# A change to a kernel

A Trainium2 kernel in raw Bass. Each change is traced through the code before it is run; then its result is given, and at the end why.

## The inputs

From the reference program:

~~~python
kernel_name = 'mk_decoder_preln_d1_seqx_r4_7ee32b'
~~~

The reference program's inputs, by name, type and shape:

~~~text
x: float32 [8, 512, 256]
ctx_1024: float32 [8, 512, 256]
L0_attn_Wq: float32 [16, 256, 16]
L0_attn_bq: float32 [16, 16]
L0_attn_Wk: float32 [16, 256, 16]
L0_attn_bk: float32 [16, 16]
L0_attn_Wv: float32 [16, 256, 16]
L0_attn_bv: float32 [16, 16]
L0_attn_Wo: float32 [256, 256]
L0_attn_bo: float32 [256]
L0_xattn_Wq: float32 [256, 256]
L0_xattn_bq: float32 [256]
L0_xattn_Wk: float32 [256, 256]
L0_xattn_bk: float32 [256]
L0_xattn_Wv: float32 [256, 256]
L0_xattn_bv: float32 [256]
L0_ffn_ln1_scale: float32 [256]
L0_ffn_ln1_shift: float32 [256]
L0_ffn_wq: float32 [256, 256]
L0_ffn_wk: float32 [256, 256]
L0_ffn_wv: float32 [256, 256]
L0_ffn_wo: float32 [256, 256]
L0_ffn_bo: float32 [256]
L0_ffn_ln2_scale: float32 [256]
L0_ffn_ln2_shift: float32 [256]
L0_ffn_gate_w: float32 [256, 8]
L0_ffn_w1: float32 [8, 256, 512]
L0_ffn_w2: float32 [8, 256, 512]
L0_ffn_w3: float32 [8, 512, 256]
~~~

## The kernel

This version passes the check below. Parts that the changes do not touch are left out, as marked.

~~~python
from contextlib import ExitStack
import concourse.bass as bass
from concourse import mybir
ALU = mybir.AluOpType
ACT = mybir.ActivationFunctionType
AX_X = mybir.AxisListType.X
F32 = mybir.dt.float32
BF16 = mybir.dt.bfloat16
I32 = mybir.dt.int32
U32 = mybir.dt.uint32
P = 128
NSEQ = 8
SEQ = 512
D = 256
KC = D // P
TT = SEQ // P
NT = NSEQ * TT
H = 16
DK = D // H
HG = 4
NG = H // HG
EPS = 1e-5
MASKED = -1e30
E_N = 8
HID = 512
HC = HID // P
MT = (2 * NSEQ * SEQ + E_N * (P - 1)) // P
REGION = NT * P + P
PAD_TILE = E_N * REGION
PLACE, WEIGHT = D, D + 1
ROW = D + 2
# ... lines 32 to 37 left out
PRO, FIRST, MID, LAST, DRAIN = -1, 0, 1, NSEQ - 1, NSEQ
# ... lines 39 to 47 left out
    at = {PRO: -1, FIRST: 0, MID: 1, LAST: NSEQ - 1, DRAIN: NSEQ}[kind] + off
# ... lines 49 to 52 left out
    def count(self, kind, bank, upto=None):
# ... lines 54 to 67 left out
        first = pro + self.count(FIRST, bank)
# ... lines 69 to 72 left out
QROWS = (0, 0, 0, 1, 1, 2)
KROWS = (0, 1, 2, 0, 1, 0)
SROWS = len(QROWS) * DK
MROWS = SROWS + 3
# ... lines 77 to 82 left out
PT_OFF = [HG * sum(SEQ - P * j for j in range(t)) for t in range(TT + 1)]
PV_AT = {1: 0, 4: 1, 7: 2, 9: 3}
VCOLS = 32
# ... lines 86 to 118 left out
def attention_phase(nc, consts, x_sb, name, w, x_dram=None, y_sb=None):
    first = x_dram is not None
# ... lines 121 to 123 left out
    with ExitStack() as ctx:
        def sb(n, shape, dt=F32):
            return ctx.enter_context(nc.sbuf_tensor(f"{name}_{n}", shape, dt))
        def sem(n):
            return ctx.enter_context(nc.semaphore(f"{name}_{n}"))
# ... lines 129 to 134 left out
            ln_scale, ln_shift = sb("ln_scale", [P, KC]), sb("ln_shift", [P, KC])
# ... lines 136 to 144 left out
        k_rows = [sb(f"k_rows{g}", [MROWS, HG, SEQ], BF16) for g in range(NG)]
# ... lines 146 to 148 left out
        max_parts = sb("max_parts", [P, P])
        max_rows = sb("max_rows", [3 * HG * TT, P], BF16)
        probs = [sb(f"probs{i}", [P, PT_OFF[TT]]) for i in range(2)]
        values = [sb(f"values{i}", [P, TT, H, VCOLS]) for i in range(2)]
# ... lines 153 to 155 left out
        ctx_t = sb("ctx_t", [P, KC, SEQ])
        row_ps = [ctx.enter_context(nc.psum_tensor(f"{name}_row{i}", [P, SEQ], F32)) for i in range(ROW_BANKS)]
        key_ps = [ctx.enter_context(nc.psum_tensor(f"{name}_key{i}", [P, SEQ], F32)) for i in range(2)]
        ctx_ps = ctx.enter_context(nc.psum_tensor(f"{name}_ctx", [P, SEQ], F32))
# ... lines 160 to 166 stand in the diff
        rows_in = [sem(f"rows_in{g}") for g in range(NG)]
        row_scores, row_max = sem("row_scores"), sem("row_max")
        max_steps, max_out = sem("max_steps"), [sem(f"max_out{i}") for i in range(2)]
        max_in = [sem(f"max_in{g}") for g in range(NG)]
        key_scores, exp_done, mask_done = sem("key_scores"), sem("exp_done"), sem("mask_done")
        pv_done, ctx_out, sums_done = sem("pv_done"), sem("ctx_out"), sem("sums_done")
        LN_ALL = 4 if first else 8
        W_ALL = 16 * (11 if first else 7)
        passed = {e: sem(f"passed_{e}") for e in ("sp", "dve", "pool")}
# ... lines 176 to 189 left out
        def late_hooks(c, kind, g, at, lag, flush=True):
            if lag <= at < NU:
                yield from hooks(c, kind, g, at - lag)
            if at == (NU - 1 if flush else NU):
                for step in range(NU - lag, NU):
                    yield from hooks(c, kind, g, step)
        def tiles(c):
            return bass.ds(c * TT, TT)
# ... lines 198 to 203 stand in the diff
                        for kc in range(KC):
                            sp.dma_start(dst[:, kc, :].rearrange("p (h k) -> p h k", h=H),
                                         src[:, kc * P:(kc + 1) * P, :].rearrange("h p k -> p h k")).then_inc(weights_in, 16)
                    for src, dst in ((w["bq"], bq), (w["bk"], bk)):
                        sp.dma_start(dst[:], src.rearrange("(c g) k -> (g k) c", c=KC),
                                     allow_slow_non_contiguous=True).then_inc(weights_in, 16)
                    sp.dma_start(bv_row[:], w["bv"].rearrange("(o h) k -> o (h k)", o=1).to_broadcast([P, D])).then_inc(weights_in, 16)
                else:
                    for src, dst in ((w["wq"], wq), (w["wk"], wk), (w["wv"], wv)):
                        sp.dma_start(dst[:], src.rearrange("(c p) n -> p c n", p=P)).then_inc(weights_in, 16)
                    for src, dst in ((w["ln_scale"], ln_scale), (w["ln_shift"], ln_shift)):
# ... lines 215 to 223 stand in the diff
                def load_rows(c, g, parity):
                    wait_apart(sp, parts_out[parity], (c - parity) * 32 + 64, passed["sp"])
                    wait(sp, key_scores, ((c - 1) * NG + (g + 1)) * NU)
                    for rows, order, j0 in ((q_rows, QROWS, 0), (k_rows, KROWS, 2)):
                        src = part_dram[parity, j0 + g // 2]
                        for r, part in enumerate(order):
                            sp.dma_start(rows[g][r * DK:(r + 1) * DK, :, :],
                                         src[part, (g % 2) * 64:(g % 2) * 64 + 64, :].rearrange("(h d) t -> d h t", h=HG)
# ... lines 232 to 238 stand in the diff
                        for step in range(NU):
                            for job, b, bank, turn in hooks(c, kind, g, step):
# ... lines 241 to 257 left out
                each_body(sp, body)
                for mg in range(NG):
# ... lines 260 to 266 stand in the diff
                    out = row_ps[u % ROW_BANKS]
                    if u == 0:
                        pe.wait_ge(rows_in[g], (c + 1) * (16 * 2 * len(QROWS)))
                    wait(pe, row_max, row_before(u, c * NG + g))
# ... lines 271 to 301 left out
                def product(out, lhs, rhs, sem_=None):
                    for kc in range(KC):
                        mm = pe.matmul(out, lhs(kc), rhs(kc), start=(kc == 0), stop=(kc == KC - 1), skip_group_check=True)
# ... lines 305 to 310 stand in the diff
                                rows_unit(*row, step)
                            if key:
# ... lines 313 to 349 left out
                                                lambda kc: wo[:, kc, :], full if t == 1 else None)
# ... lines 351 to 357 stand in the diff
                    n = SEQ - kt * P
                    if u == 0:
                        wait(act, pv_done, c * NG + (g - 1))
                    act.wait_ge(key_scores, (c * NG + g) * NU + (u + 1))
                    at = PT_OFF[kt] + heads[0] * n
                    act.activation(probs[g % 2][:, at:at + len(heads) * n], key_ps[(u + g) % 2][:, 0:len(heads) * n],
                                   ACT.Exp, scale=DK ** -0.5).then_inc(exp_done, 1)
                def body(c, kind, parity):
                    for g, row, key, pvg in slots(c, kind):
# ... lines 367 to 400 left out
                        if pvg:
                            pc, pg = pvg
                            act.wait_ge(pv_done, pc * NG + (pg + 1))
                            act.activation(ctx_raw[:], ctx_ps[:], ACT.Copy).then_inc(ctx_out, 1)
# ... lines 405 to 418 stand in the diff
                        ins = dve.bn_stats(stats[:, t, :], src(t))
                    ins.then_inc(ln_steps, 1)
                    wait_apart(dve, ln_steps, base + 1, passed["dve"])
                    for t in range(TT):
                        ins = dve.bn_aggr(mv[:, t, :], stats[:, t, :])
                    ins.then_inc(ln_steps, 1)
                    dve.wait_ge(ln_steps, base + 2)
                    dve.tensor_scalar(var_eps[:], mv[:, :, 1], EPS, None, ALU.add).then_inc(ln_steps, 1)
                def ln_apply(b, n, src, dst):
                    dve.wait_ge(rstd_done, b * (LN_ALL // 4) + (n + 1))
# ... lines 429 to 446 left out
                def max_to_parts(b, g):
# ... lines 448 to 459 left out
                    dve.tensor_copy(max_parts[:, m:2 * m], max_bf[:])
# ... lines 461 to 466 stand in the diff
                                n = (qt + 1) * P
                                dve.wait_ge(row_scores, (c * NG + g) * NU + (step + 1))
# ... lines 469 to 477 left out
                            for job, b, bank, turn in hooks(c, kind, g, step):
# ... lines 479 to 506 left out
                                elif job in ("wo0", "wo1"):
# ... lines 508 to 510 left out
                                    xs = x_sb[:, bass.ds(b * TT + 2 * k, 2), :]
                                    src = misc_ps[bank][:].rearrange("p (t n) -> p t n", t=2)
                                    if first:
                                        dve.tensor_tensor(xs, src, xs, ALU.add).then_inc(misc_free[bank], 1)
                                    else:
                                        ys = y_sb[:, bass.ds(b * TT + 2 * k, 2), :]
                                        dve.tensor_tensor(ys, src, ys, ALU.add).then_inc(misc_free[bank], 1)
                                        dve.wait_ge(misc_free[bank], turn + 1)
                                        dve.tensor_tensor(xs, ys, xs, ALU.add)
# ... lines 520 to 528 stand in the diff
                                for kt in range(TT):
                                    if step == KEY_DONE[kt] - 1:
                                        wait_apart(pool, exp_done, (kc_ * NG + kg) * NU + KEY_DONE[kt], passed["pool"])
                                        p = probs[kg % 2][:, PT_OFF[kt]:PT_OFF[kt + 1]].rearrange("p (h n) -> p h n", h=HG)[:, :, 0:P]
                                        pool.affine_select(out=p, in_=p, compare_op=ALU.is_ge, fill=0.0, base=0,
                                                           pattern=[[0, HG], [1, P]], channel_multiplier=-1).then_inc(mask_done, 1)
                            for job, b, bank, turn in hooks(c, kind, g, step):
                                n_ln = LN_ALL // 4
                                if job == "norm1":
                                    pool.wait_ge(ln_steps, b * LN_ALL + 3)
# ... lines 539 to 552 left out
def make_constants(nc, ctx):
# ... lines 554 to 557 left out
    filled = ctx.enter_context(nc.semaphore("filled"))
    with nc.Block() as block:
        @block.gpsimd
        def _(pool):
            pool.memset(minus_half[:], -0.5)
            pool.memset(ident[:], 0.0)
            pool.memset(ident_bf[:], 0.0)
            pool.memset(neg_mask[:], 0.0).then_inc(filled, 1)
            pool.wait_ge(filled, 1)
            for t in (ident, ident_bf):
                pool.affine_select(out=t[:], in_=t[:], compare_op=ALU.not_equal, fill=1.0, base=0,
                                   pattern=[[-1, P]], channel_multiplier=1)
            pool.affine_select(out=neg_mask[:], in_=neg_mask[:], compare_op=ALU.is_ge, fill=MASKED, base=0,
                               pattern=[[0, HG], [-1, P]], channel_multiplier=1).then_inc(filled, 1)
# ... lines 572 to 581 left out
CROSS_TURNS = Turns(CROSS_HOOKS)
CROSS_STEPS = 3
def cross_phase(nc, consts, x_sb, w, ctx_dram):
    ident, minus_half = consts["ident"], consts["minus_half"]
    with ExitStack() as ctx:
        def sb(n, shape, dt=F32):
            return ctx.enter_context(nc.sbuf_tensor(f"cross_{n}", shape, dt))
        def psum(n):
            return [ctx.enter_context(nc.psum_tensor(f"cross_{n}{i}", [P, SEQ], F32)) for i in range(2)]
        def sem(n):
            return ctx.enter_context(nc.semaphore(f"cross_{n}"))
# ... lines 593 to 602 left out
        values = [sb(f"values{i}", [P, TT, D]) for i in range(2)]
# ... lines 604 to 608 left out
        weights_in, w_full, w_ready = sem("weights_in"), sem("w_full"), sem("w_ready")
        ctx_loaded = [sem(f"ctx_loaded{i}") for i in range(2)]
        ln_steps, rstd_done = sem("ln_steps"), sem("rstd_done")
# ... lines 612 to 614 left out
        passed = sem("passed")
        W_ALL = 6 * 16
# ... lines 617 to 627 left out
        with nc.Block() as block:
            @block.sync
            def _(sp):
                for src, dst in zip((w["wq"], w["wk"], w["wv"]), w_rows):
                    sp.dma_start(dst[:], src.rearrange("(c p) n -> p c n", p=P)).then_inc(weights_in, 16)
                for src, dst in ((w["bq"], bq), (w["bk"], bk)):
                    sp.dma_start(dst[:], src.rearrange("(c p) -> p c", p=P),
                                 allow_slow_non_contiguous=True).then_inc(weights_in, 16)
                sp.dma_start(bv_row[:], w["bv"].rearrange("(o n) -> o n", o=1).to_broadcast([P, D])).then_inc(weights_in, 16)
                sp.dma_start(ctx_in_sb[0][:], ctx_dram[0].rearrange("(t p) d -> p t d", p=P)).then_inc(ctx_loaded[0], 16)
                sp.dma_start(ctx_in_sb[1][:], ctx_dram[1].rearrange("(t p) d -> p t d", p=P)).then_inc(ctx_loaded[1], 16)
                mid_turns = CROSS_TURNS.count(MID, 1)
                at = CROSS_TURNS.before(-1, PRO, "ct1") + 1
                sp.wait_ge(misc_free[1], at)
                sp.dma_start(ctx_in_sb[0][:], ctx_dram[2].rearrange("(t p) d -> p t d", p=P)).then_inc(ctx_loaded[0], 16)
                at = CROSS_TURNS.before(0, FIRST, "ct1") + 1
                sp.wait_ge(misc_free[1], at)
                sp.dma_start(ctx_in_sb[1][:], ctx_dram[3].rearrange("(t p) d -> p t d", p=P)).then_inc(ctx_loaded[1], 16)
                with sp.Fori(0, (NSEQ - 4) // 2) as i:
                    for k in range(2):
                        sp.wait_ge(misc_free[1], i * (2 * mid_turns) + (at + (k + 1) * mid_turns))
                        sp.dma_start(ctx_in_sb[k][:], ctx_dram[bass.ds(i * 2 + (4 + k), 1), :, :].rearrange("o (t p) d -> p (o t) d", p=P)
                                     ).then_inc(ctx_loaded[k], 16)
# ... lines 651 to 746 left out
            def _(dve):
                dve.wait_ge(weights_in, W_ALL)
                def body(c, kind, parity):
                    for qt, score, turn_, out_ in slots(c, kind):
# ... lines 751 to 766 left out
                        for step in range(CROSS_STEPS):
                            for job, b, bank, turn in hooks(c, kind, qt, step):
# ... lines 769 to 784 left out
                                elif job[0] == "v":
                                    k = int(job[-1])
                                    dve.wait_ge(misc_full[bank], turn + 1)
                                    dve.tensor_tensor(values[1 - parity][:, 2 * k:2 * k + 2, :], misc_ps[bank][:].rearrange("p (t n) -> p t n", t=2),
                                                      bv_row[:].unsqueeze(1).to_broadcast([P, 2, D]), ALU.add).then_inc(misc_free[bank], 1)
                each_body(dve, body)
            @block.gpsimd
            def _(pool):
                def body(c, kind, parity):
                    if runs(kind, 1):
                        b = c + 1
# ... lines 796 to 802 stand in the diff
    tile_expert, tile_row = keep("tile_expert", [1, MT + 1], I32), keep("tile_row", [1, MT + 1], I32)
    ln_scale, ln_shift = keep("ln_scale", [P, KC]), keep("ln_shift", [P, KC])
    with ExitStack() as inner:
        def sb(n, shape, dt=F32):
            return inner.enter_context(nc.sbuf_tensor(f"route_{n}", shape, dt))
        def sem(n):
            return inner.enter_context(nc.semaphore(f"route_{n}"))
        def psum(n):
            return inner.enter_context(nc.psum_tensor(f"route_{n}", [P, SEQ], F32))
# ... lines 812 to 814 left out
        rows = [[sb(f"rows{i}{k}", [P, TT, ROW]) for k in range(2)] for i in range(2)]
# ... lines 816 to 820 left out
        base, picked = sb("base", [P, TT, E_N]), sb("picked", [P, TT, 2, E_N])
        row_f = sb("row_f", [P, TT, 2])
        row_of = [sb(f"row_of{i}", [P, TT, 2], U32) for i in range(2)]
# ... lines 824 to 833 stand in the diff
        gate_ps = [psum(f"gate{i}") for i in range(2)]
        count_ps = psum("count")
        loaded, made, set_up = sem("loaded"), sem("made"), sem("set_up")
        ln_steps, rstd_done, copied = sem("ln_steps"), sem("rstd_done"), sem("copied")
        turned, ht_done, gated = sem("turned"), sem("ht_done"), sem("gated")
        steps, diff_done, chosen_done, counted, ratio_done, rows_done = (
# ... lines 840 to 847 stand in the diff
            @block.sync
            def _(sp):
                sp.dma_start(gate[:], w["gate_w"].rearrange("(c p) n -> p c n", p=P)).then_inc(loaded, 16)
                for src, dst in ((w["ln2_scale"], ln_scale), (w["ln2_shift"], ln_shift)):
                    sp.dma_start(dst[:], src.rearrange("(c p) -> p c", p=P), allow_slow_non_contiguous=True).then_inc(loaded, 16)
                for name, dst, chunks in weights["parts"]:
# ... lines 854 to 867 stand in the diff
                                   pattern=[[1, P]], channel_multiplier=-1).then_inc(made, 1)
                pool.memset(ones_bf[:], 1.0)
# ... lines 870 to 876 stand in the diff
                        pool.tensor_tensor(rstd[:], var_eps[:], minus_half[:].to_broadcast([P, TT]), ALU.pow).then_inc(rstd_done, 1)
                    if runs(kind, 0):
                        pool.wait_ge(rows_done, c + 1)
                        wait_apart(pool, copied, c + 1, passed_pool)
                        for t in range(TT):
                            for k in range(2):
# ... lines 883 to 893 stand in the diff
            def _(pe):
                pe.wait_ge(loaded, 48)
                pe.wait_ge(made, 4)
# ... lines 897 to 922 left out
            def _(act):
                act.wait_ge(loaded, 48)
                def body(c, kind, parity):
                    if runs(kind, 0):
                        act.wait_ge(diff_done, c + 1)
                        act.activation(ratio[:], diff[:], ACT.Exp).then_inc(ratio_done, 1)
                    if runs(kind, 1):
                        b, i = c + 1, 1 - parity
                        act.wait_ge(turned, b + 1)
                        for kc in range(KC):
                            ins = act.activation(ht[i][:, kc, :], turn_ps[i][kc][:], ACT.Identity, scale=ln_scale[:, kc:kc + 1],
                                                 bias=ln_shift[:, kc:kc + 1])
                        ins.then_inc(ht_done, 1)
                        act.activation(rows[i][1][:, :, 0:D], rows[i][0][:, :, 0:D], ACT.Copy).then_inc(copied, 1)
                each_body(act, body)
            @block.vector
# ... lines 939 to 945 stand in the diff
                dve.wait_ge(set_up, 2)
                def body(c, kind, parity):
                    if runs(kind, 1):
                        b = c + 1
                        for t in range(TT):
                            ins = dve.bn_stats(stats[:, t, :], y_sb[:, b * TT + t, :])
                        ins.then_inc(ln_steps, 1)
                        wait_apart(dve, ln_steps, b * 4 + 1, passed)
# ... lines 954 to 958 left out
                    if runs(kind, 0):
                        step = 0
                        def done(ins, apart=False):
                            nonlocal step
                            step += 1
                            ins.then_inc(steps, 1)
                            if apart:
                                wait_apart(dve, steps, c * STEPS + step, passed)
                            else:
                                dve.wait_ge(steps, c * STEPS + step)
# ... lines 969 to 978 left out
                        for k in range(2):
                            ins = dve.tensor_tensor(one_hot[:, :, k, :], iota_e[:].unsqueeze(1).to_broadcast([P, TT, E_N]),
                                                    expert_of[:, :, k:k + 1].to_broadcast([P, TT, E_N]), ALU.is_equal)
                        done(ins)
                        dve.tensor_tensor(chosen[:], one_hot[:, :, 0, :], one_hot[:, :, 1, :], ALU.add).then_inc(chosen_done, 1)
                        dve.wait_ge(ratio_done, c + 1)
                        done(dve.tensor_scalar(denom[:], ratio[:], 1.0, None, ALU.add))
                        weight = [rows[parity][k][:, :, WEIGHT] for k in range(2)]
# ... lines 987 to 993 stand in the diff
                                               next_row[parity][:].unsqueeze(1).to_broadcast([P, TT, E_N]), ALU.add))
                        for k in range(2):
                            ins = dve.tensor_tensor(picked[:, :, k, :], one_hot[:, :, k, :], base[:], ALU.mult)
                        done(ins)
                        dve.tensor_reduce(row_f[:], picked[:], AX_X, ALU.add).then_inc(rowf_done, 1)
# ... lines 999 to 1001 left out
                    if runs(kind, 1):
                        b, i = c + 1, 1 - parity
                        wait(dve, scattered[i], (b - i) * (TT * 16))
                        dve.wait_ge(rstd_done, b + 1)
                        for t in range(TT):
                            ins = dve.tensor_scalar(rows[i][0][:, t, 0:D], y_sb[:, b * TT + t, :], mv[:, t, 0:1], rstd[:, t:t + 1], ALU.subtract, ALU.mult)
                        ins.then_inc(ln_steps, 1)
                each_body(dve, body)
                dve.wait_ge(steps, NSEQ * STEPS)
                step = NSEQ * STEPS
                def done(ins):
                    nonlocal step
# ... lines 1014 to 1021 stand in the diff
                shift = P.bit_length() - 1
                done(dve.tensor_scalar(padded_i[:], padded_i[:], shift, None, ALU.logical_shift_right))
                done(dve.tensor_copy(n_tiles[:], padded_i[:]))
                done(dve.tensor_tensor_scan(tiles_upto[:], ones[:], n_tiles[:], 0.0, ALU.mult, ALU.add))
# ... lines 1026 to 1030 left out
                done(dve.scalar_tensor_tensor(out=tile_f[:], in0=iota_t[:], scalar=float(P), in1=tile_f[:], op0=ALU.mult, op1=ALU.add))
                done(dve.tensor_scalar(tile_f[:], tile_f[:], float(PAD_TILE), None, ALU.min))
                done(dve.tensor_copy(tile_row[:], tile_f[:]))
                done(dve.tensor_reduce(tile_f[:], passed_tile[:], AX_X, ALU.add))
# ... lines 1035 to 1041 stand in the diff
        def sb(n, shape, dt=F32):
            return [ctx.enter_context(nc.sbuf_tensor(f"expert_{n}{i}", shape, dt)) for i in range(2)]
        def psum(n, count):
            return [ctx.enter_context(nc.psum_tensor(f"expert_{n}{i}", [P, HID], F32)) for i in range(count)]
        def sem(n):
            return ctx.enter_context(nc.semaphore(f"expert_{n}"))
        meta = sb("meta", [P, ROW - D])
        rows, rows_t = sb("rows", [P, D]), sb("rows_t", [P, KC, P])
        silu, hidden, hidden_t, result = sb("silu", [P, HID]), sb("hidden", [P, HID]), sb("hidden_t", [P, HC, P]), sb("result", [P, D])
        turn_ps, a_ps, b_ps, ht_ps, out_ps = psum("turn", 1), psum("a", 2), psum("b", 2), psum("ht", 1), psum("out", 2)
        passed = sem("passed")
# ... lines 1053 to 1056 left out
        stored = [sem(f"stored{i}") for i in range(2)]
# ... lines 1058 to 1071 left out
        with nc.Block() as block:
# ... lines 1073 to 1095 left out
            @block.gpsimd
            def _(pool):
                def scatter(j, k):
# ... lines 1099 to 1106 stand in the diff
                    for k in range(2):
                        scatter(i * 2 + (2 + k), k)
                scatter(MT - 1, 0)
                pool.wait_ge(stored[0], (MT // 2 + 1) * 16)
                pool.wait_ge(stored[1], MT // 2 * 16)
            @block.tensor
            def _(pe):
                pe.wait_ge(weights["in"], 3 * E_N * 16)
# ... lines 1115 to 1146 left out
            def _(act):
                def step(j, k):
                    turn, hid, out = parts(j)
                    if out is not None:
                        act.wait_ge(ht_full, out + 1)
                        act.activation(hidden_t[k][:].rearrange("p c n -> p (c n)"), ht_ps[0][:], ACT.Copy).then_inc(ht_done, 1)
                    if turn is not None:
                        act.wait_ge(turned, turn + 1)
                        for kc in range(KC):
                            ins = act.activation(rows_t[k][:, kc, :], turn_ps[0][:, kc * P:(kc + 1) * P], ACT.Identity,
                                                 scale=ln_scale[:, kc:kc + 1], bias=ln_shift[:, kc:kc + 1])
                        ins.then_inc(rows_t_done, 1)
                    if hid is not None:
                        act.wait_ge(a_done, hid + 1)
                        act.activation(silu[1 - k][:], a_ps[1 - k][:], ACT.Silu).then_inc(silu_done, 1)
                each_step(act, step)
            @block.vector
            def _(dve):
                def step(j, k):
                    turn, hid, out = parts(j)
                    if hid is not None:
                        h = 1 - k
                        dve.wait_ge(silu_done, hid + 1)
                        dve.wait_ge(b_done, hid + 1)
                        dve.tensor_tensor(hidden[h][:], b_ps[h][:], silu[h][:], ALU.mult).then_inc(hidden_done, 1)
                    if out is not None:
                        dve.wait_ge(out_full, out + 1)
                        wait(dve, stored[k], (out - k) * 8)
# ... lines 1175 to 1215 stand in the diff
        cross_phase(nc, consts, x_sb, {n: a["L0_xattn_" + m] for n, m in dict(
            wq="Wq", wk="Wk", wv="Wv", bq="bq", bk="bk", bv="bv").items()}, a["ctx_1024"])
        with ExitStack() as moe:
            y_sb = moe.enter_context(nc.sbuf_tensor("y_sb", [P, NT, D], F32))
            attention_phase(nc, consts, x_sb, "ffn", {n: a["L0_ffn_" + m] for n, m in dict(
                wq="wq", wk="wk", wv="wv", wo="wo", bo="bo", ln_scale="ln1_scale", ln_shift="ln1_shift").items()}, y_sb=y_sb)
            w1, w2 = (moe.enter_context(nc.sbuf_tensor(n, [P, E_N, KC, HID], F32)) for n in ("w1_sb", "w2_sb"))
            w3 = moe.enter_context(nc.sbuf_tensor("w3_sb", [P, E_N, HC, D], F32))
# ... lines 1224 to 1232 stand in the diff
def kernel(**inputs):
    import numpy as _np
# ... lines 1235 to 1247 left out
~~~

## The check

Each version is built for the chip and then run in the instruction-level simulator with its race detector on. The run must end, and the outputs must be finite and agree with the reference within bounds. A version can fail by a data race, a semaphore race, a deadlock, NaN or inf, wrong values, a read of memory that it has not written, or a refusal by the build. The simulator fills memory that was never written with NaN and refuses most reads of bytes that still belong to an earlier tile.

## Change 1, to the kernel above

~~~diff
--- before.py
+++ after.py
@@ -160,7 +160,7 @@
         misc_ps = [ctx.enter_context(nc.psum_tensor(f"{name}_misc{i}", [P, SEQ], F32)) for i in range(2)]
         weights_in = sem("weights_in")
         x_in = [sem(f"x_in{i}") for i in range(2)]
-        setup_done = sem("setup_done")
+        setup_done, ones_done = sem("setup_done"), sem("ones_done")
         ln_steps, rstd_done, resid_done = sem("ln_steps"), sem("rstd_done"), sem("resid_done")
         proj_done, split_done, low_done = sem("proj_done"), sem("split_done"), sem("low_done")
         parts_out = [sem(f"parts_out{i}") for i in range(2)]
@@ -198,6 +198,12 @@
         with nc.Block() as block:
             @block.sync
             def _(sp):
+                def load_x(c, parity):
+                    sp.dma_start(x_sb[:, tiles(c), :],
+                                 x_dram[bass.ds(c, 1), :, :].rearrange("o (t p) d -> p (o t) d", p=P)).then_inc(x_in[parity], 16)
+                if first:
+                    load_x(0, 0)
+                    load_x(1, 1)
                 sp.dma_start(wo[:], w["wo"].rearrange("(c p) n -> p c n", p=P)).then_inc(weights_in, 16)
                 if first:
                     for src, dst in ((w["wq"], wq), (w["wk"], wk), (w["wv"], wv)):
@@ -215,9 +221,6 @@
                         sp.dma_start(dst[:], src.rearrange("(c p) -> p c", p=P),
                                      allow_slow_non_contiguous=True).then_inc(weights_in, 16)
                 sp.dma_start(bo_row[:], w["bo"].rearrange("(o n) -> o n", o=1).to_broadcast([P, D])).then_inc(weights_in, 16)
-                def load_x(c, parity):
-                    sp.dma_start(x_sb[:, tiles(c), :],
-                                 x_dram[bass.ds(c, 1), :, :].rearrange("o (t p) d -> p (o t) d", p=P)).then_inc(x_in[parity], 16)
                 def store_parts(c, j, parity):
                     sp.wait_ge(low_done, c * 4 + (j + 1))
                     sp.dma_start(part_dram[parity, j].rearrange("s p t -> p s t"), parts[j][:]).then_inc(parts_out[parity], 16)
@@ -232,7 +235,7 @@
                                          ).then_inc(rows_in[g], 16)
                 def body(c, kind, parity):
                     if first and kind in (PRO, FIRST):
-                        for b in range(4) if kind == PRO else range(4, NSEQ):
+                        for b in range(2, 4) if kind == PRO else range(4, NSEQ):
                             wait(sp, x_in[b % 2], b // 2 * 16)
                             load_x(b, b % 2)
                     for g, row, key, pv in slots(c, kind):
@@ -260,7 +263,6 @@
                     sp.wait_ge(max_in[mg], 16 * NSEQ)
             @block.tensor
             def _(pe):
-                pe.wait_ge(setup_done, 1)
                 def rows_unit(c, g, u):
                     qt, heads = ROW_UNITS[u]
                     n = (qt + 1) * P
@@ -305,6 +307,9 @@
                     if sem_ is not None:
                         mm.then_inc(sem_, 1)
                 def body(c, kind, parity):
+                    if kind == FIRST:
+                        pe.wait_ge(setup_done, 1)
+                        pe.wait_ge(ones_done, NG)
                     for g, row, key, pvg in slots(c, kind):
                         for step in range(NU):
                             if row:
@@ -351,7 +356,6 @@
                 each_body(pe, body)
             @block.scalar
             def _(act):
-                act.wait_ge(setup_done, 1)
                 act.wait_ge(weights_in, W_ALL)
                 def exp_unit(c, g, u):
                     kt, heads = KEY_UNITS[u]
@@ -405,14 +409,6 @@
                 each_body(act, body)
             @block.vector
             def _(dve):
-                for g in range(NG):
-                    dve.memset(k_rows[g][SROWS:MROWS, :, :], 1.0)
-                for i in range(2):
-                    dve.memset(values[i][:, :, :, DK:DK + 1], 1.0)
-                    dve.memset(values[i][:, :, :, DK + 1:VCOLS], 0.0)
-                dve.memset(max_parts[:], 0.0).then_inc(setup_done, 1)
-                dve.wait_ge(setup_done, 1)
-                dve.wait_ge(weights_in, W_ALL)
                 def ln_stats(b, n, src):
                     base = b * LN_ALL + n * 4
                     for t in range(TT):
@@ -461,6 +457,13 @@
                     dve.tensor_tensor(max_parts[:, 2 * m:3 * m], max_rest[:], max_bf[:], ALU.subtract).then_inc(max_steps, 1)
                 def body(c, kind, parity):
                     for g, row, key, pvg in slots(c, kind):
+                        if kind == PRO and g == 1:
+                            for i in range(2):
+                                dve.memset(values[i][:, :, :, DK:DK + 1], 1.0)
+                                dve.memset(values[i][:, :, :, DK + 1:VCOLS], 0.0)
+                            dve.memset(max_parts[:], 0.0).then_inc(setup_done, 1)
+                            dve.wait_ge(setup_done, 1)
+                            dve.wait_ge(weights_in, W_ALL)
                         for step in range(NU):
                             if row:
                                 qt, heads = ROW_UNITS[step]
@@ -520,9 +523,14 @@
                 each_body(dve, body)
             @block.gpsimd
             def _(pool):
-                pool.wait_ge(weights_in, W_ALL)
                 def body(c, kind, parity):
                     for g, row, key, pvg in slots(c, kind):
+                        if kind == PRO and g == 1:
+                            pool.wait_ge(rstd_done, LN_ALL // 4)
+                            for n, rows in enumerate(k_rows):
+                                pool.memset(rows[SROWS:MROWS, :, :], 1.0).then_inc(ones_done, 1)
+                                pool.wait_ge(ones_done, n + 1)
+                            pool.wait_ge(weights_in, W_ALL)
                         for step in range(NU):
                             if key:
                                 kc_, kg = key
@@ -796,7 +804,7 @@
                         pool.wait_ge(ln_steps, b * 4 + 3)
                         pool.tensor_tensor(rstd[:], var_eps[:], minus_half[:].to_broadcast([P, TT]), ALU.pow).then_inc(rstd_done, 1)
                 each_body(pool, body)
-def routing_phase(nc, ctx, consts, y_sb, w, sorted_dram, weights):
+def routing_phase(nc, ctx, consts, x_sb, y_sb, w, sorted_dram, result_dram, weights):
     ident, minus_half = consts["ident"], consts["minus_half"]
     def keep(n, shape, dt=F32):
         return ctx.enter_context(nc.sbuf_tensor(f"moe_{n}", shape, dt))
@@ -824,10 +832,9 @@
         next_row = [sb(f"next_row{i}", [P, E_N]) for i in range(2)]
         iota_i, iota_e = sb("iota_i", [P, E_N], I32), sb("iota_e", [P, E_N])
         iota_ti, iota_t = sb("iota_ti", [1, MT + 1], I32), sb("iota_t", [1, MT + 1])
-        iota_pi, iota_p = sb("iota_pi", [P, 1], I32), sb("iota_p", [P, 1])
-        place = sb("place", [P, NT, 2], I32)
+        place = sb("place", [P, NT], I32)
         before_bf, ones_bf, ones = sb("before_bf", [P, P], BF16), sb("ones_bf", [P, P], BF16), sb("ones", [P, E_N])
-        pad_row, pad_at, pad_f = sb("pad_row", [P, ROW]), sb("pad_at", [P, E_N], U32), sb("pad_f", [P, E_N])
+        pad_row, pad_at = sb("pad_row", [P, ROW]), sb("pad_at", [1, E_N], I32)
         padded, padded_i, n_tiles, tiles_upto = sb("padded", [P, E_N]), sb("padded_i", [P, E_N], I32), sb("n_tiles", [P, E_N]), sb("tiles_upto", [P, E_N])
         passed_tile, skipped, tile_f = sb("passed_tile", [1, MT + 1, E_N]), sb("skipped", [1, MT + 1, E_N]), sb("tile_f", [1, MT + 1])
         turn_ps = [[psum(f"turn{i}{k}") for k in range(2)] for i in range(2)]
@@ -840,8 +847,8 @@
             sem(n) for n in ("steps", "diff_done", "chosen_done", "counted", "ratio_done", "rows_done"))
         rowf_done = sem("rowf_done")
         scattered = [sem(f"scattered{i}") for i in range(2)]
-        pads_done, padded_out, passed = sem("pads_done"), sem("padded_out"), sem("passed")
-        pads_out, passed_pool = sem("pads_out"), sem("passed_pool")
+        pads_done, rows_out, passed = sem("pads_done"), sem("rows_out"), sem("passed")
+        passed_pool = sem("passed_pool")
         MADE_ALL = 5
         STEPS = 9
         with nc.Block() as block:
@@ -854,14 +861,21 @@
                     for e in range(E_N):
                         sp.dma_start(dst[:, e], w[name][e].rearrange("(c p) n -> p c n", p=P)).then_inc(weights["in"], 16)
                 sp.wait_ge(set_up, 2)
-                sp.dma_start(sorted_dram[PAD_TILE:PAD_TILE + P, :], pad_row[:]).then_inc(padded_out, 16)
-                sp.wait_ge(padded_out, 16)
+                sp.dma_start(sorted_dram[PAD_TILE:PAD_TILE + P, :], pad_row[:]).then_inc(rows_out, 16)
+                sp.dma_start(result_dram[NT * P:(NT + 1) * P, :], pad_row[:, 0:D]).then_inc(rows_out, 16)
+                for c in range(NSEQ):
+                    sp.dma_start(result_dram[c * SEQ:(c + 1) * SEQ, :].rearrange("(t p) d -> p t d", p=P),
+                                 x_sb[:, c * TT:(c + 1) * TT, :]).then_inc(rows_out, 16)
+                sp.wait_ge(pads_done, 1)
+                for e in range(E_N):
+                    at = sp.value_load(pad_at[0:1, e:e + 1], min_val=0, max_val=PAD_TILE - P)
+                    sp.dma_start(sorted_dram[bass.ds(at, P), :], pad_row[:]).then_inc(rows_out, 16)
+                sp.wait_ge(rows_out, (2 + NSEQ + E_N) * 16)
             @block.gpsimd
             def _(pool):
                 pool.iota(iota_i[:], pattern=[[1, E_N]], base=0, channel_multiplier=0)
                 pool.iota(iota_ti[:], pattern=[[1, MT + 1]], base=0, channel_multiplier=0)
-                pool.iota(iota_pi[:], pattern=[[0, 1]], base=0, channel_multiplier=1)
-                pool.iota(place[:], pattern=[[P, NT], [NT * P, 2]], base=0, channel_multiplier=1).then_inc(made, 1)
+                pool.iota(place[:], pattern=[[P, NT]], base=0, channel_multiplier=1).then_inc(made, 1)
                 pool.memset(before_bf[:], 1.0).then_inc(made, 1)
                 pool.wait_ge(made, 2)
                 pool.affine_select(out=before_bf[:], in_=before_bf[:], compare_op=ALU.is_ge, fill=0.0, base=-1,
@@ -870,7 +884,7 @@
                 pool.memset(ones[:], 1.0)
                 pool.memset(pad_row[:], 0.0).then_inc(made, 1)
                 pool.wait_ge(made, 4)
-                pool.iota(pad_row[:, PLACE:PLACE + 1].bitcast(I32), pattern=[[0, 1]], base=2 * NT * P, channel_multiplier=1).then_inc(made, 1)
+                pool.iota(pad_row[:, PLACE:PLACE + 1].bitcast(I32), pattern=[[0, 1]], base=NT * P, channel_multiplier=1).then_inc(made, 1)
                 def body(c, kind, parity):
                     if runs(kind, 1):
                         pool.wait_ge(ln_steps, c * 4 + 7)
@@ -883,11 +897,6 @@
                                 pool.indirect_dma_start(out=sorted_dram, out_offset=bass.IndirectOffsetOnAxis(ap=row_of[parity][:, t, k:k + 1], axis=0),
                                                         in_=rows[parity][k][:, t, :], in_offset=None).then_inc(scattered[parity], 16)
                 each_body(pool, body)
-                pool.wait_ge(pads_done, 1)
-                for e in range(E_N):
-                    pool.indirect_dma_start(out=sorted_dram, out_offset=bass.IndirectOffsetOnAxis(ap=pad_at[:, e:e + 1], axis=0),
-                                            in_=pad_row[:], in_offset=None).then_inc(pads_out, 16)
-                pool.wait_ge(pads_out, E_N * 16)
                 for i in range(2):
                     pool.wait_ge(scattered[i], NSEQ // 2 * 2 * TT * 16)
             @block.tensor
@@ -939,7 +948,6 @@
             def _(dve):
                 dve.wait_ge(made, MADE_ALL)
                 dve.tensor_copy(iota_t[:], iota_ti[:])
-                dve.tensor_copy(iota_p[:], iota_pi[:])
                 dve.tensor_copy(iota_e[:], iota_i[:]).then_inc(set_up, 1)
                 dve.wait_ge(set_up, 1)
                 dve.tensor_scalar(next_row[0][:], iota_e[:], float(REGION), None, ALU.mult).then_inc(set_up, 1)
@@ -987,7 +995,7 @@
                         done(dve.reciprocal(weight[0], denom[:]))
                         dve.tensor_tensor(weight[1], weight[0], ratio[:], ALU.mult)
                         for k in range(2):
-                            dve.tensor_copy(rows[parity][k][:, :, PLACE].bitcast(I32), place[:, bass.ds(c * TT, TT), k])
+                            dve.tensor_copy(rows[parity][k][:, :, PLACE].bitcast(I32), place[:, bass.ds(c * TT, TT)])
                         dve.wait_ge(counted, c + 1)
                         dve.tensor_tensor(next_row[1 - parity][:], count_ps[:, TT * E_N:(TT + 1) * E_N], next_row[parity][:], ALU.add)
                         done(dve.tensor_tensor(base[:], count_ps[:, 0:TT * E_N].rearrange("p (t e) -> p t e", t=TT),
@@ -1014,8 +1022,7 @@
                     step += 1
                     ins.then_inc(steps, 1)
                     dve.wait_ge(steps, step)
-                done(dve.tensor_tensor(pad_f[:], next_row[0][:], iota_p[:].to_broadcast([P, E_N]), ALU.add))
-                dve.tensor_copy(pad_at[:], pad_f[:]).then_inc(pads_done, 1)
+                dve.tensor_copy(pad_at[:], next_row[0][0:1, :]).then_inc(pads_done, 1)
                 done(dve.scalar_tensor_tensor(out=padded[:], in0=iota_e[:], scalar=-float(REGION), in1=next_row[0][:], op0=ALU.mult, op1=ALU.add))
                 done(dve.tensor_scalar(padded[:], padded[:], float(P - 1), None, ALU.add))
                 done(dve.tensor_copy(padded_i[:], padded[:]))
@@ -1035,7 +1042,7 @@
                 done(dve.tensor_scalar(tile_f[:], tile_f[:], float(E_N - 1), None, ALU.min))
                 done(dve.tensor_copy(tile_expert[:], tile_f[:]))
     return tile_expert, tile_row, ln_scale, ln_shift
-def expert_phase(nc, consts, weights, tile_expert, tile_row, ln_scale, ln_shift, sorted_dram, expert_dram):
+def expert_phase(nc, consts, weights, tile_expert, tile_row, ln_scale, ln_shift, sorted_dram, result_dram):
     ident = consts["ident"]
     w1, w2, w3 = (dst for _, dst, _ in weights["parts"])
     with ExitStack() as ctx:
@@ -1099,8 +1106,8 @@
                     pool.wait_ge(result_done, j + 1)
                     wait(pool, stored[1 - k], (j - k) * 8 + (16 if k else 0))
                     wait_apart(pool, meta_in[k], (j - k) * 8 + 16, passed)
-                    pool.indirect_dma_start(out=expert_dram, out_offset=bass.IndirectOffsetOnAxis(ap=meta[k][:, 0:1].bitcast(U32), axis=0),
-                                            in_=result[k][:], in_offset=None).then_inc(stored[k], 16)
+                    pool.indirect_dma_start(out=result_dram, out_offset=bass.IndirectOffsetOnAxis(ap=meta[k][:, 0:1].bitcast(U32), axis=0),
+                                            in_=result[k][:], in_offset=None, compute_op=ALU.add).then_inc(stored[k], 16)
                 for j in range(2):
                     scatter(j, j)
                 with pool.Fori(0, MT // 2 - 1) as i:
@@ -1175,41 +1182,18 @@
                         dve.wait_ge(meta_in[k], (out - k) * 8 + 16)
                         dve.tensor_scalar(result[k][:], out_ps[k][:, 0:D], meta[k][:, 1:2], None, ALU.mult).then_inc(result_done, 1)
                 each_step(dve, step)
-def combine_phase(nc, x_sb, expert_dram, out_dram):
-    RING = 3
-    with ExitStack() as ctx:
-        got = [[ctx.enter_context(nc.sbuf_tensor(f"got{i}_{k}", [P, TT, D], F32)) for k in range(2)] for i in range(RING)]
-        fetched = [ctx.enter_context(nc.semaphore(f"fetched{i}")) for i in range(RING)]
-        summed, stored = ctx.enter_context(nc.semaphore("summed")), ctx.enter_context(nc.semaphore("stored"))
-        with nc.Block() as block:
-            @block.sync
-            def _(sp):
-                for c in range(NSEQ):
-                    if c >= RING:
-                        sp.wait_ge(summed, 2 * (c - RING + 1))
-                    for k in range(2):
-                        first = (k * NSEQ + c) * SEQ
-                        sp.dma_start(got[c % RING][k][:], expert_dram[first:first + SEQ, :].rearrange("(t p) d -> p t d", p=P)
-                                     ).then_inc(fetched[c % RING], 16)
-            @block.vector
-            def _(dve):
-                for c in range(NSEQ):
-                    dve.wait_ge(fetched[c % RING], (c // RING + 1) * 32)
-                    xs = x_sb[:, c * TT:(c + 1) * TT, :]
-                    for k in range(2):
-                        dve.tensor_tensor(xs, got[c % RING][k][:], xs, ALU.add).then_inc(summed, 1)
-                        dve.wait_ge(summed, 2 * c + k + 1)
-            @block.scalar
-            def _(act):
-                for c in range(NSEQ):
-                    act.wait_ge(summed, 2 * c + 2)
-                    act.dma_start(out_dram[c].rearrange("(t p) d -> p t d", p=P), x_sb[:, c * TT:(c + 1) * TT, :]).then_inc(stored, 16)
-                act.wait_ge(stored, NSEQ * 16)
+def output_phase(nc, result_dram, out_dram):
+    with nc.semaphore("copied_out") as copied_out, nc.Block() as block:
+        @block.sync
+        def _(sp):
+            for c in range(NSEQ):
+                sp.dma_start(out_dram[c], result_dram[c * SEQ:(c + 1) * SEQ, :]).then_inc(copied_out, 16)
+            sp.wait_ge(copied_out, NSEQ * 16)
 def decoder_layer(nc, a, out_dram):
     with ExitStack() as ctx:
         x_sb = ctx.enter_context(nc.sbuf_tensor("x_sb", [P, NT, D], F32))
         sorted_dram = nc.dram_tensor("sorted_rows", (PAD_TILE + P, ROW), F32).ap()
-        expert_dram = nc.dram_tensor("expert_rows", ((2 * NT + 1) * P, D), F32).ap()
+        result_dram = nc.dram_tensor("result_rows", ((NT + 1) * P, D), F32).ap()
         consts = make_constants(nc, ctx)
         attention_phase(nc, consts, x_sb, "self", {n: a["L0_attn_" + m] for n, m in dict(
             wq="Wq", wk="Wk", wv="Wv", wo="Wo", bq="bq", bk="bk", bv="bv", bo="bo").items()}, x_dram=a["x"])
@@ -1224,9 +1208,9 @@
             weights = {"in": moe.enter_context(nc.semaphore("expert_weights_in")),
                        "parts": [("w1", w1, KC), ("w2", w2, KC), ("w3", w3, HC)]}
             w = {n: a["L0_ffn_" + n] for n in ("gate_w", "ln2_scale", "ln2_shift", "w1", "w2", "w3")}
-            tiles = routing_phase(nc, moe, consts, y_sb, w, sorted_dram, weights)
-            expert_phase(nc, consts, weights, *tiles, sorted_dram, expert_dram)
-        combine_phase(nc, x_sb, expert_dram, out_dram)
+            tiles = routing_phase(nc, moe, consts, x_sb, y_sb, w, sorted_dram, result_dram, weights)
+            expert_phase(nc, consts, weights, *tiles, sorted_dram, result_dram)
+        output_phase(nc, result_dram, out_dram)
 _INS = ["x", "ctx_1024"] + ["L0_attn_" + n for n in ("Wq", "bq", "Wk", "bk", "Wv", "bv", "Wo", "bo")] + [
     "L0_xattn_" + n for n in ("Wq", "bq", "Wk", "bk", "Wv", "bv")] + [
     "L0_ffn_" + n for n in ("ln1_scale", "ln1_shift", "wq", "wk", "wv", "wo", "bo", "ln2_scale", "ln2_shift", "gate_w", "w1", "w2", "w3")]
~~~

### Trace

1. Hunks in order.
- Attention semaphores: `ones_done` is new.
- SP: `load_x(0, 0)` and `load_x(1, 1)` move to the front, and the PRO loop starts at 2.
- PE: `setup_done` is awaited at FIRST, together with `ones_done` at NG=4.
- ACT: its `setup_done` wait goes.
- DVE: memsets of `values` and `max_parts`, plus the `weights_in` wait, move to PRO g==1.
- Pool: memsets of `k_rows[g][96:99]` and its `weights_in` wait sit at PRO g==1, behind `rstd_done`.
- Routing: `place` becomes [P,NT], `pad_at` becomes [1,8] I32, `iota_p` and `pad_f` go. SP writes the pads through registers, and `result_dram` is seeded from `x_sb`. `padded_out` and `pads_out` become `rows_out`.
- Expert: the scatter becomes an accumulate into `result_dram`.
- Combine: replaced by a DRAM-to-DRAM copy.

2. x loads. Before, b=0 and b=1 waited for 0, b=2 for x_in[0]>=16, b=3 for x_in[1]>=16. Now the first two are issued up front, and b=2 and b=3 keep `b // 2 * 16` = 16. FIRST keeps 4..7, with waits 32, 32, 48, 48. Each parity still has at most one load in flight, so the counts are unambiguous. `load_x` is now defined before both uses.

3. Ones in `k_rows`. MROWS is 96+3=99, so the memset covers partitions 96..98. `load_rows` writes `rows[g][r * DK:(r + 1) * DK]` for r up to 5, partitions 0..95. The two do not overlap, so a prefetch during PRO is harmless. Each of the four memsets increments `ones_done`, and PE waits for 4 before its FIRST slots. The target is SBUF bf16, which Pool can write. PE can only need the ones once scores exist for sequence 0, because PRO stands at c=-1. The FIRST wait closes this.

4. `max_parts` and `values`. Could they be used before the memset? The DVE's own `max_to_parts` belongs to row work, after PRO. The memset of `values` touches columns 16..31 only, and the projected value occupies 0..15, so a PRO projection writes other bytes. PE reads both only in FIRST or later, behind `setup_done`>=1. That increment sits on the last of the DVE memsets; ScalarE/VectorE queues are strict FIFO by the Trainium skill's PSUM page. ACT no longer waits, and its printed work (exp, Copy of `ctx_ps`) reads none of the memset buffers. Who writes the value columns is left out.

5. Could Pool deadlock at `pool.wait_ge(rstd_done, LN_ALL // 4)`? The value is 1 for "self" and 2 for "ffn", and Pool itself makes these increments in its norm jobs. The wait stands at the start of g==1, so both norm jobs of sequence 0 must be in g==0 of PRO. The hook table is left out. The printed lines show only that the threshold equals the number of norms per sequence, and that `norm1` waits for `ln_steps >= 3` at b=0, reachable once x is in. This stays a residual risk, with no printed line showing failure.

6. Weights. DVE in PRO g==0 now runs without `weights_in`. Its printed g==0-style work is `bn_stats`, `bn_aggr` and the epsilon add, none of which reads weights. The bias jobs of q, k and v need projections, which come after normalising and transposing. PE never waited for weights through `setup_done`, since that increment preceded the DVE's weights wait. ACT still waits for W_ALL first. Whether a bias job lies in g==0 is in left-out lines. DVE's g==1 wait cannot block SP, whose weight loads are all issued ahead of its body.

7. `place` values. The iota gives 128*T+p for T in 0..31, a maximum of 4095. For sequence c it takes columns 4c..4c+3, and both k copies get the same token row. The output slice `rows[parity][k][:, :, PLACE]` is [P,4] and the input is [P,4]. The `x_sb` seed uses "(t p) d -> p t d", so tile T partition p is row 128T+p: equal. Pads get 4096+p, with a maximum of 4223, inside (32+1)*128=4224 rows. `made` still reaches 5: place, before_bf, affine, pad_row, pad iota.

8. Pads. REGION = 32*128+128 = 4224 and PAD_TILE = 33792. `next_row[0]` is final because c=7 writes `next_row[1 - parity]` with parity 1. The wait at NSEQ*STEPS is after that write, whose following `base` write carries a step increment. Values below 2^24 convert exactly. `pad_at` increments `pads_done`, SP waits for 1, then loads it. The largest start is 7*4224+4096=33664=PAD_TILE-P, which equals `max_val`. The slice of 128 rows ends at 33792, in bounds.

9. Do pad writes meet the real scatters still in flight? Expert e has real rows e*4224 up to `next_row`-1, and the pad is `next_row`..+127, ending at most at (e+1)*4224. These rows are disjoint, as is the PAD_TILE block. The pad covers the rest of the expert's last tile, so every row read later is written. Pool's block still ends on `scattered[i]` >= 4*2*4*16=512.

10. `rows_out`: 1 pad tile + 1 result pad + 8 seeds + 8 pads = 18 DMAs, 288 increments. The wait is (2+8+8)*16=288, the full total, so no partial completions can satisfy it. The source `pad_row` is complete at `set_up`>=2, which follows `made`>=5. `x_sb` was last written by DVE in the ffn block; the block boundary already separates such phases where freed SBUF is reused by DMAs, and routing writes no `x_sb`.

11. The removed `done(pad_f)` shortens the tail by one step. The local `step` counts afresh from what is issued, and each wait uses that value, so the numbering follows.

12. Accumulating scatter. The Trainium skill's DMA page says accumulate is for GpSimd, that indices must be unique within one DMA, and that another access of the same bytes must await the earlier semaphore.
- Uniqueness: a tile belongs to one expert, a token's two choices are meant to be different experts (the selection lines are left out), and pads differ by p.
- Order: j=1 waits for stored[0]>=16; j=2 for stored[1]>=16; j=3 for stored[0]>=32. MT is 9208//128=71, so j=70 waits for stored[1]>=560, all 35 odd scatters. Each scatter therefore waits for its predecessor in full, and the chain covers all earlier ones.
- Seed: written before routing's block ends, by step 10. Pad tiles repeated at the end add zero rows to 4096..4223, which were set to zero.

13. Output. The final waits are stored[0]>=576 (36 scatters) and stored[1]>=560. The copy follows in a new block, with 8 disjoint DMAs of [512,256] and a wait for 128. The sum is x plus both expert terms, in a different order only. SBUF use falls by the `got` ring.

14. Build: `value_load` on SP from a [1,1] I32 slice, then `bass.ds(at, P)` on a DRAM row axis, is a plain runtime offset. Eight loads use some registers; the builder's limit is not shown.

15. Weighing: no fault is established. The riskiest new access is the accumulate into `result_dram`, closed by `wait(pool, stored[1 - k], ...)` and by `sp.wait_ge(rows_out, (2 + NSEQ + E_N) * 16)`. The remaining doubt is the unseen placement of PRO hooks in steps 5 and 6. The forecast is that it passes.

Verdict before the run: it passes the check (chance of passing: 77 in 100).

### Result

The version passed the check.

## Why change 1 passed

A near version failed with a data race:

~~~text
RaceCondition: Serialization hazard (Pool instruction with Q7 core 6 writing SBUF partitions 96-111 then Pool instruction with Q7 core 0 writing SBUF partitions 96-111): the earlier instruction is Pool instruction #14 and engine Pool is only synchronized with Pool instructions through #12 when the current instruction issues; two Q7 cores both reading, or both writing, the same 16 SBUF partitions at the same time can corrupt data and hang the Pool engine (seen on trn2 hardware). Make the Pool engine wait for the earlier instruction's completion before it issues the current one.
Earlier instruction:
[cut]
~~~

From that version to this one (the hunks that bear on the fault; 10 others are left out):

~~~diff
--- before.py
+++ after.py
@@ -310,5 +310,5 @@
                     if kind == FIRST:
                         pe.wait_ge(setup_done, 1)
-                        pe.wait_ge(ones_done, 1)
+                        pe.wait_ge(ones_done, NG)
                     for g, row, key, pvg in slots(c, kind):
                         for step in range(NU):
@@ -527,7 +527,8 @@
                     for g, row, key, pvg in slots(c, kind):
                         if kind == PRO and g == 1:
-                            for rows in k_rows:
-                                ins = pool.memset(rows[SROWS:MROWS, :, :], 1.0)
-                            ins.then_inc(ones_done, 1)
+                            pool.wait_ge(rstd_done, LN_ALL // 4)
+                            for n, rows in enumerate(k_rows):
+                                pool.memset(rows[SROWS:MROWS, :, :], 1.0).then_inc(ones_done, 1)
+                                pool.wait_ge(ones_done, n + 1)
                             pool.wait_ge(weights_in, W_ALL)
                         for step in range(NU):
~~~

The fragile place is Pool at `kind == PRO and g == 1`. The decider is the message's rule: Pool must wait before a different Q7 core writes the same 16 partitions.

`k_rows[g][SROWS:MROWS]` covers partitions 96 to 98. Cores count from the operand's start partition, so core 0 serves 96-111 in these memsets. In a Pool instruction that starts at partition 0, core 6 serves them.

The near version issued the memsets with no wait before them. Its message says core 6 wrote 96-111 in #14, while Pool was synchronized only through #12 when a core 0 write issued. The names are cut; likely #14 is the `rstd` computation that increments `rstd_done`, and the later one is a ones memset.

This version first runs `pool.wait_ge(rstd_done, LN_ALL // 4)`: 1 for "self", 2 for "ffn", one per norm of sequence 0. Then `pool.wait_ge(ones_done, n + 1)` follows each memset, so later Pool work starting at partition 0 also finds them complete. PE now waits for all NG = 4 increments. The GPSIMD page of the Trainium skill gives the ground: a core starts its next instruction when its own share is done. The passing kernel before the change filled these rows with `dve.memset`, so no Q7 core was involved.

On a chip. No chip run of this version is shown, and a pass in the simulator leaves that open.

The trace in hindsight. The forecast was right. Recounted: 71 tiles, 36 and 35 scatters, 288 increments, largest pad start 33664.

The trace missed the main risk. Step 3 accepted the Pool memsets with "which Pool can write" and never looked at their Pool neighbours. Step 5 read the `rstd_done` wait only as a possible deadlock, not as the line that orders core 6 before core 0. Step 15 therefore named the accumulating scatter as riskiest; step 12's chain of waits for it holds.

The run settles, in the simulator, that the wait of step 5 is met and that no unready weight of step 6 is read. Both steps rested on left-out hooks. Distinct experts in step 12 rested on left-out selection lines, and step 14 left the builder's register limit open; the version built.

To carry over. When a memset that starts at a high partition moves onto Pool, work out which Q7 core serves those partitions in it and in its Pool neighbours, and check for a completion wait on both sides.
